# A change to a kernel

A Trainium2 kernel in Tile for eight cores. Each change is traced through the code before it is run; then its result is given, and at the end why.

## The inputs

From the reference program:

~~~python
kernel_name = 'mk_macaron_d1_jaxref_r8_f149ac'
_drawn_inputs = setup_float32
def setup_float32(seed: int=0):
    np.random.seed(seed)
    _w = jnp.asarray
    def _L0_attn_setup():
        import jax, jax.numpy as jnp
        import numpy as np
        H = 512
        D = H // 4
        key = jax.random.key(0)
        k1, k2, k3, k4, k5 = jax.random.split(key, 5)
        x = jax.random.normal(k1, (4, 512, H), dtype=jnp.float32)
        s_in = 1.0 / np.sqrt(H)
        Wqkv = jax.random.normal(k2, (H, 3 * D), dtype=jnp.float32) * s_in
        bqkv = jax.random.normal(k3, (3 * D,), dtype=jnp.float32) * 0.01
        Wo = jax.random.normal(k4, (D, H), dtype=jnp.float32) * (1.0 / np.sqrt(D))
        bo = jax.random.normal(k5, (H,), dtype=jnp.float32) * 0.01
        return {'x': x, 'Wqkv': Wqkv, 'bqkv': bqkv, 'Wo': Wo, 'bo': bo}
    _L0_attn_in = _L0_attn_setup()
    def _L0_ffn_setup():
        import jax, jax.numpy as jnp
        import numpy as np
        TOP_K = 2
        key = jax.random.key(0)
        k0, k1, k2 = jax.random.split(key, 3)
        B, S, D, H, E = (4, 256, 512, 512, 8)
        sc = 1.0 / np.sqrt(D).astype(np.float32)
        x = jax.random.normal(k0, (B, S, D), dtype=jnp.float32)
        W_gate = jax.random.normal(k1, (D, E), dtype=jnp.float32) * sc
        b_gate = jnp.zeros((E,), dtype=jnp.float32)
        W_e = jax.random.normal(k2, (E, D, H), dtype=jnp.float32) * sc
        b_e = jnp.zeros((E, H), dtype=jnp.float32)
        return {'x': x, 'W_gate': W_gate, 'b_gate': b_gate, 'W_e': W_e, 'b_e': b_e}
    _L0_ffn_in = _L0_ffn_setup()
    _d = {'L0_attn_x': _L0_attn_in['x'], 'L0_attn_Wqkv': _L0_attn_in['Wqkv'], 'L0_attn_bqkv': _L0_attn_in['bqkv'], 'L0_attn_Wo': _L0_attn_in['Wo'], 'L0_attn_bo': _L0_attn_in['bo'], 'L0_ffn_W_gate': _L0_ffn_in['W_gate'], 'L0_ffn_b_gate': _L0_ffn_in['b_gate'], 'L0_ffn_W_e': _L0_ffn_in['W_e'], 'L0_ffn_b_e': _L0_ffn_in['b_e']}
    _x0 = _d['L0_attn_x']
    _d['L0_attn_x'] = jax.random.normal(jax.random.fold_in(jax.random.key(0), 1), (4, 256, 512), dtype=_x0.dtype)
    del _x0
    return _d
def setup_float32(seed=0):
    import zlib
    import numpy as np
    out = dict(_drawn_inputs(seed))
    spreads = {'L0_ffn_b_gate': (0.0, 0.1), 'L0_ffn_b_e': (0.0, 0.1)}
    factors = {'L0_attn_bqkv': 2.964, 'L0_attn_bo': 4.171}
    for name, (base, spread) in spreads.items():
        noise = np.random.default_rng([zlib.crc32(name.encode()), seed]).standard_normal(out[name].shape)
        drawn = base * np.exp(spread * noise) if base else spread * noise
        out[name] = jnp.asarray(drawn.astype(out[name].dtype))
    for name, factor in factors.items():
        out[name] = (out[name] * factor).astype(out[name].dtype)
    return out
def setup_inputs():
    return {k: jnp.asarray(v).astype(jnp.bfloat16) for k, v in setup_float32(0).items()}
~~~

## The kernel

This version passes the check below.

~~~python
import concourse.tile as tile
import concourse.bass as bass
from concourse import mybir
from concourse.masks import make_identity
from concourse.libnrt import PhysicalAddress, get_dma_mask_from_physical, logical_to_physical_core_id
BF = mybir.dt.bfloat16
F32 = mybir.dt.float32
AF = mybir.ActivationFunctionType
OP = mybir.AluOpType
AX = mybir.AxisListType
ENG = mybir.EngineType
EPS = 1e-5
PIECES = ((0, 256), (256, 512))
FULL = (0, 1, 4, 2)
NM = 2
MEXP = (0, 1, 4)
H = 512
QSCALE = 1.0 / (128.0 ** 0.5)
def input_shard_spec():
    return {"L0_attn_x": (("core_a", "core_b"), None, None)}
def phys_of(arm, r):
    lg = arm.logical - arm.logical % 8 + r
    return logical_to_physical_core_id(lg % 128, arm.node_id_4)
def kernel(tc, ins, outs):
    nc = tc.nc
    x = ins["L0_attn_x"]
    we = ins["L0_ffn_W_e"]
    be = ins["L0_ffn_b_e"]
    wg = ins["L0_ffn_W_gate"]
    bg = ins["L0_ffn_b_gate"]
    wqkv = ins["L0_attn_Wqkv"]
    bqkv = ins["L0_attn_bqkv"]
    wo = ins["L0_attn_Wo"]
    bo = ins["L0_attn_bo"]
    out = outs[0].rearrange("b (h p) f -> p (b h) f", p=128)
    def after(dma, inst):
        tc.add_manual_dep(dma.ins, inst.ins.name,
                          mybir.DependencyInfo(mybir.DependencyClass.Sync, mybir.DependencyReason.DATA),
                          reason="keep the DMA engines free for the exchange")
    with tc.sbuf_pool(name="sb", bufs=1) as sb, \
         tc.sbuf_pool(name="rb", bufs=6) as rb, \
         tc.psum_pool(name="pf", bufs=3) as pf, \
         tc.psum_pool(name="pr", bufs=NM) as pr, \
         tc.psum_pool(name="pt", bufs=2) as pt, \
         tc.psum_pool(name="pd", bufs=1) as pd, \
         tc.manual_schedule(engines={ENG.PE, ENG.DVE, ENG.Activation, ENG.SP, ENG.Pool}):
        xall = sb.tile([128, 2, 512], BF, name="xall")
        nc.sync.dma_start(out=xall[:, 0], in_=x[0, 0:128])
        nc.sync.dma_start(out=xall[:, 1], in_=x[0, 128:256])
        ones = sb.tile([128, 512], BF, name="ones")
        nc.vector.memset(ones[:], 1.0)
        par_ac = nc.scalar.snap(nc.scalar.partition_id() % 2)
        par_pl = nc.gpsimd.snap(nc.gpsimd.partition_id() % 2)
        par_dv = nc.vector.snap(nc.vector.partition_id() % 2)
        W = [sb.tile([128, 4, 512], BF, name=f"W{e}") for e in range(8)]
        def wsrc(par, j):
            src = par * 4 + j if j < 4 else (j - 4) + 4 - par * 4
            return we[bass.ds(src, 1)].rearrange("o (k p) h -> p (o k) h", p=128)
        wgs = sb.tile([128, 4, 8], BF, name="wgs")
        nc.sync.dma_start(out=wgs[:], in_=wg.rearrange("(k p) e -> p k e", p=128), allow_slow_non_contiguous=True)
        bgb = sb.tile([128, 8], BF, name="bgb")
        nc.sync.dma_start(out=bgb[:], in_=bg.rearrange("(o e) -> o e", o=1).to_broadcast([128, 8]))
        w0 = wsrc(par_ac, 0)
        nc.scalar.dma_start(out=W[0][:, 0:2], in_=w0[:, 0:2])
        nc.scalar.dma_start(out=W[0][:, 2:4], in_=w0[:, 2:4])
        nc.scalar.preload_act_table_set("natural_log_exp_and_others")
        par_sp = nc.sync.snap(nc.sync.partition_id() % 2)
        wos = sb.tile([128, 512], BF, name="wos")
        br1 = sb.tile([128, 512], BF, name="br1")
        br2 = sb.tile([128, 2, 512], BF, name="br2")
        w1, w2, w3 = (wsrc(par_sp, j) for j in (1, 2, 3))
        nc.sync.dma_start(out=W[1][:, 0:2], in_=w1[:, 0:2])
        nc.sync.dma_start(out=W[1][:, 2:4], in_=w1[:, 2:4])
        nc.sync.dma_start(out=br1[0:128:32, :], in_=be[bass.ds(par_sp * 4, 4)])
        nc.sync.dma_start(out=W[2][:, 0:2], in_=w2[:, 0:2])
        nc.sync.dma_start(out=W[2][:, 2:4], in_=w2[:, 2:4])
        bq = sb.tile([128, 3], BF, name="bq")
        nc.sync.dma_start(out=bq[:], in_=bqkv.rearrange("(j p) -> p j", p=128), allow_slow_non_contiguous=True)
        nc.sync.dma_start(out=W[3][:, 0:2], in_=w3[:, 0:2])
        nc.sync.dma_start(out=wos[:], in_=wo[:, :])
        nc.sync.dma_start(out=W[3][:, 2:4], in_=w3[:, 2:4])
        bob = sb.tile([128, 512], BF, name="bob")
        nc.sync.dma_start(out=bob[:], in_=bo.rearrange("(o f) -> o f", o=1).to_broadcast([128, 512]))
        boT = sb.tile([128, 4], BF, name="boT")
        nc.sync.dma_start(out=boT[:], in_=bo.rearrange("(k p) -> p k", p=128), allow_slow_non_contiguous=True)
        wq = sb.tile([128, 4, 384], BF, name="wq")
        nc.sync.dma_start(out=wq[:], in_=wqkv.rearrange("(k p) f -> p k f", p=128))
        nc.sync.dma_start(out=br2[0:96:32, 0, :], in_=be[bass.ds(par_sp * 4, 3)])
        nc.sync.dma_start(out=br2[96:97, 0, :], in_=be[bass.ds(4 - par_sp * 4, 1)])
        nc.sync.dma_start(out=br2[0:1, 1, :], in_=be[bass.ds(par_sp * 4 + 3, 1)])
        nc.sync.dma_start(out=br2[32:128:32, 1, :], in_=be[bass.ds(5 - par_sp * 4, 3)])
        nc.sync.dma_start(out=W[4][:], in_=wsrc(par_sp, 4))
        ident = sb.tile([128, 128], BF, name="ident")
        make_identity(nc, ident[:])
        cst = sb.tile([128, 2], F32, name="cst")
        nc.gpsimd.memset(cst[:, 0:1], -0.5)
        nc.gpsimd.memset(cst[:, 1:2], 0.5)
        bg4 = sb.tile([128, 8], BF, name="bg4")
        nc.gpsimd.tensor_scalar(bg4[:], bgb[:], 0.25, None, OP.mult)
        recv = sb.tile([128, 512], BF, name="recv")
        kv = sb.tile([128, 2, 128], BF, name="kv")
        kvr = sb.tile([128, 2, 128], BF, name="kvr")
        gat = [sb.tile([128, 8, b - a], BF, name=f"gat{a}") for a, b in PIECES]
        y_part = sb.tile([128, 512], BF, name="y_part")
        Mr = sb.tile([128, 512], BF, name="Mr")
        vwr = sb.tile([128, 512], BF, name="vwr")
        dmy = pd.tile([128, 512], F32, name="dmy", tag="dmy")
        def warm(n, N=512):
            for i in range(n):
                nc.tensor.matmul(dmy[:, 0:N], lhsT=ones[:, 0:128], rhs=ones[:, 0:N], start=True, stop=True)
        def stats(src, tag):
            st = sb.tile([128, 6], F32, name=f"st{tag}")
            mv = sb.tile([128, 2], F32, name=f"mv{tag}")
            nc.vector.bn_stats(st[:], src)
            nc.vector.bn_aggr(mv[:], st[:])
            return mv
        def center(src, mv, tag):
            xc = sb.tile([128, 512], BF, name=f"xc{tag}")
            for h in range(2):
                nc.vector.tensor_scalar(xc[:, 256 * h:256 * h + 256], src[:, 256 * h:256 * h + 256], mv[:, 0:1], None, OP.subtract)
            return xc
        def powers(ss, eps, signs, tag):
            v0 = sb.tile([128, 1], F32, name=f"v0{tag}")
            lv = sb.tile([128, 1], F32, name=f"lv{tag}")
            nc.gpsimd.tensor_scalar(v0[:], ss[:, 0:1], eps, None, OP.add)
            nc.scalar.activation(lv[:], ss[:, 1:2], AF.Ln, bias=v0[:])
            rs = []
            for i in signs:
                rs.append(sb.tile([128, 1], F32, name=f"rs{tag}{len(rs)}"))
                nc.scalar.activation(rs[-1][:], lv[:], AF.Exp, scale=0.5 * i)
            return rs
        def transpose_pe(xc):
            tps = []
            for h in range(2):
                tp = pt.tile([128, 2, 128], BF, name="tp")
                for k in range(2):
                    c = 128 * (2 * h + k)
                    nc.tensor.transpose(tp[:, k], xc[:, c:c + 128], ident[:])
                tps.append(tp)
            return tps
        def evac_T(tps, tag, engines):
            t = [sb.tile([128, 2, 128], BF, name=f"xT{tag}_{h}") for h in range(2)]
            for h in range(2):
                if engines[h] == "v":
                    nc.vector.tensor_copy(t[h][:], tps[h][:])
                else:
                    nc.scalar.copy(t[h][:], tps[h][:])
            return t
        def diag(col, f, tag):
            dg = sb.tile([128, 128], BF, name=f"dg{tag}")
            nc.vector.tensor_scalar(dg[:], ident[:], col, f, OP.mult, OP.mult)
            return dg
        def spread_pe(dg):
            bp = pt.tile([128, 128], F32, name="bp", tag="tp")
            nc.tensor.matmul(bp[:], lhsT=ones[:, 0:128], rhs=dg[:], start=True, stop=True)
            return bp
        def gate_pe(xT):
            lp = pt.tile([128, 8], F32, name="lp", tag="tp")
            for k in range(4):
                nc.tensor.matmul(lp[:], lhsT=xT[k // 2][:, k % 2], rhs=wgs[:, k], start=(k == 0), stop=(k == 3))
            return lp
        def gate_mask(lp, rs, std, tag):
            lg = sb.tile([128, 8], F32, name=f"lg{tag}")
            nc.vector.scalar_tensor_tensor(lg[:], bg4[:], std, lp if tag == "c" else lp[:], OP.mult, OP.add)
            m8 = sb.tile([128, 8], F32, name=f"m8{tag}")
            nc.vector.max(m8[:], lg[:])
            nc.vector.memset(m8[:, 2:8], 3.0e38)
            mr = sb.tile([128, 8], F32, name=f"mr{tag}")
            nc.vector.match_replace(mr[:], m8[:], lg[:], -3.0e38)
            mk = sb.tile([128, 8], F32, name=f"mk{tag}")
            for g in range(2):
                if g == 1 and tag != "c":
                    continue
                off = par_dv * 4 if g == 0 else 4 - par_dv * 4
                nc.vector.tensor_scalar(mk[:, 4 * g:4 * g + 4], mr[:, bass.ds(off, 4)], -1.0e38, rs, OP.is_le, OP.mult)
            return mk
        xsrc = {s: xall[:, bass.ds(par_dv if s == 0 else 1 - par_dv, 1), :].rearrange("p o f -> p (o f)") for s in (0, 1)}
        mv, xc, rs, xT, mk, sT = {}, {}, {}, {}, {}, {}
        def center1(s):
            sm = sb.tile([128, 2], F32, name=f"sm{s}")
            xc[s] = sb.tile([128, 512], BF, name=f"xc{s}")
            for h in range(2):
                cs = slice(256 * h, 256 * h + 256)
                nc.vector.tensor_scalar(xc[s][:, cs], xsrc[s][:, cs], 1.0 / H, 0.0, OP.mult, OP.add, accum_out=sm[:, h:h + 1])
            for h in range(2):
                cs = slice(256 * h, 256 * h + 256)
                nc.vector.tensor_scalar(xc[s][:, cs], xsrc[s][:, cs], sm[:, 0:1], sm[:, 1:2], OP.subtract, OP.subtract)
        def powers1(s):
            mv[s] = stats(xsrc[s], s)
            ve = sb.tile([128, 1], F32, name=f"ve{s}")
            rs[s] = sb.tile([128, 2], F32, name=f"rs{s}")
            nc.gpsimd.tensor_scalar(ve[:], mv[s][:, 1:2], 16.0, 16.0 * EPS, OP.mult, OP.add)
            nc.gpsimd.tensor_tensor(rs[s][:], ve[:].to_broadcast([128, 2]), cst[:, 0:2], OP.pow)
        units = [(0, 1), (0, 0), (1, 1), (2, 1), (3, 1), (1, 0), (2, 0), (3, 0)]
        psu, done = {}, {}
        def bank(u):
            if u not in psu:
                pool, tag = (pr, "res") if u in (3, 4) else (pd, "dmy") if u == 5 else (pf, "ps")
                psu[u] = pool.tile([128, 512], F32, name="psu", tag=tag)
            return psu[u]
        def main1(u, ks=range(4)):
            e, s = units[u]
            o = bank(u)
            for k in ks:
                done[u] = done.get(u, 0) + 1
                nc.tensor.matmul(o[:], lhsT=xT[s][k // 2][:, k % 2], rhs=W[e][:, k], start=(done[u] == 1), stop=(done[u] == 5))
        def bias1(us):
            for u in us:
                e, s = units[u]
                o = bank(u)
                done[u] = done.get(u, 0) + 1
                nc.tensor.matmul(o[:], lhsT=sT[s][32 * e:32 * e + 1, :], rhs=br1[32 * e:32 * e + 1, :], start=(done[u] == 1), stop=(done[u] == 5))
        xr = sb.tile([128, 512], F32, name="xr")
        yacc = sb.tile([128, 512], BF, name="yacc")
        sx = sb.tile([128, 1], F32, name="sx")
        sr = sb.tile([128, 1], F32, name="sr")
        sr6 = sb.tile([128, 1], F32, name="sr6")
        r7 = sb.tile([128, 512], BF, name="r7")
        def evac1(u):
            e, s = units[u]
            if u == 0:
                nc.scalar.activation(yacc[:], psu[u][:], AF.Relu, scale=mk[s][:, e:e + 1])
                return
            if u == 7:
                nc.scalar.activation(r7[:], psu[u][:], AF.Relu, scale=mk[s][:, e:e + 1], accum_out=sr[:])
                return
            r = rb.tile([128, 512], BF, name="r")
            if u == 6:
                nc.scalar.activation(r[:], psu[u][:], AF.Relu, scale=mk[s][:, e:e + 1], accum_out=sr6[:])
                return r
            nc.scalar.activation(r[:], psu[u][:], AF.Relu, scale=mk[s][:, e:e + 1])
            if s == 1:
                nc.vector.tensor_tensor(y_part[:] if u == 4 else yacc[:], yacc[:], r[:], OP.add)
            return r
        def sT_make(dg, tag):
            bp = spread_pe(dg)
            t = sb.tile([128, 128], BF, name=f"sT{tag}")
            nc.scalar.copy(t[:], bp[:])
            return t
        warm(7)
        center1(1)
        tps1 = transpose_pe(xc[1])
        center1(0)
        xT[1] = evac_T(tps1, 1, "aa")
        powers1(1)
        powers1(0)
        main1(0, (0, 1))
        tps0 = transpose_pe(xc[0])
        main1(0, (2, 3))
        xT[0] = evac_T(tps0, 0, "aa")
        dg1 = diag(rs[1][:, 1:2], 0.25, 1)
        main1(1)
        lp1 = gate_pe(xT[1])
        mk[1] = gate_mask(lp1, rs[1][:, 0:1], rs[1][:, 1:2], 1)
        dg0 = diag(rs[0][:, 1:2], 0.25, 0)
        main1(2)
        sT[1] = sT_make(dg1, 1)
        lp0 = gate_pe(xT[0])
        mk[0] = gate_mask(lp0, rs[0][:, 0:1], rs[0][:, 1:2], 0)
        main1(3)
        sT[0] = sT_make(dg0, 0)
        main1(5, (0, 1))
        bias1([0, 2, 3, 4])
        main1(5, (2, 3))
        main1(4)
        bias1([1, 5, 6, 7])
        wosc = sb.tile([128, 512], BF, name="wosc")
        wom = sb.tile([128, 1], F32, name="wom")
        nc.vector.tensor_scalar(wosc[:], wos[:], 1.0 / H, 0.0, OP.mult, OP.add, accum_out=wom[:])
        bqf = sb.tile([128, 3], F32, name="bqf")
        nc.gpsimd.tensor_copy(bqf[:], bq[:])
        bqb = sb.tile([128, 128], BF, name="bqb")
        nc.gpsimd.tensor_scalar(bqb[:], ones[:, 0:128], bqf[:, 0:1], QSCALE, OP.mult, OP.mult)
        womb = sb.tile([128, 1], BF, name="womb")
        nc.gpsimd.tensor_copy(womb[:], wom[:])
        nc.vector.tensor_scalar(wosc[:], wos[:], wom[:], None, OP.subtract)
        woTp = pt.tile([128, 4, 128], BF, name="woTp", tag="tp")
        for k in range(4):
            nc.tensor.transpose(woTp[:, k], wosc[:, 128 * k:128 * k + 128], ident[:])
        for u in (0, 2, 3, 4):
            evac1(u)
        woT = sb.tile([128, 4, 128], BF, name="woT")
        nc.vector.tensor_copy(woT[:], woTp[:])
        r1 = evac1(1)
        r5 = evac1(5)
        main1(6)
        bsp = pt.tile([128, 4], F32, name="bsp", tag="tp")
        nc.tensor.matmul(bsp[:], lhsT=ones[:, 0:128], rhs=boT[:], start=True, stop=True)
        main1(7)
        bm = sb.tile([128, 1], F32, name="bm")
        bsj = sb.tile([128, 4], F32, name="bsj")
        boTc = sb.tile([128, 4], F32, name="boTc")
        with tc.collective(replica_groups=[list(range(8))], shared_outs=[recv[:], kvr[:], vwr[:], Mr[:]] + [g[:] for g in gat], sems=4 + 2 * len(PIECES)) as cc:
            def pair_send(dst, src, sem):
                for arm in tc.SwitchCoreId([ENG.Pool], n=128):
                    pdst = phys_of(arm, (arm.logical % 8) ^ 1)
                    pa = PhysicalAddress.from_phys(pdst)
                    mask = get_dma_mask_from_physical(arm.pa.phys, pdst)
                    cc.remote_dma(dst, src, remote_sem=cc.sems[sem], pid=pa.pnc, routing_id=pa.rid, dma_engine_mask=mask)
                    cc.wait_inc(cc.sems[sem], bin(mask).count("1"), acquire=[dst])
            pair_send(recv[:], y_part[:], 0)
            nc.vector.tensor_tensor(xr[:], xsrc[0], r1[:], OP.add)
            rr = sb.tile([128, 512], BF, name="rr")
            nc.vector.tensor_tensor(rr[:], recv[:], r5[:], OP.add)
            r6 = evac1(6)
            nc.vector.scalar_tensor_tensor(xr[:], xr[:], 1.0, rr[:], OP.mult, OP.add, accum_out=sx[:])
            nc.scalar.activation(bsj[:], bsp[:], AF.Copy, scale=1.0 / H, accum_out=bm[:])
            nc.gpsimd.tensor_scalar(boTc[:], boT[:], bm[:], None, OP.subtract)
            s67 = sb.tile([128, 1], F32, name="s67")
            nc.gpsimd.tensor_tensor(s67[:], sx[:], sr6[:], OP.add)
            evac1(7)
            r67 = sb.tile([128, 512], BF, name="r67")
            for h in range(2):
                cs = slice(256 * h, 256 * h + 256)
                q = nc.vector.tensor_tensor(r67[:, cs], r6[:, cs], r7[:, cs], OP.add)
            after(nc.sync.dma_start(out=W[5][:], in_=wsrc(par_sp, 5)), q)
            m1 = sb.tile([128, 1], F32, name="m1")
            nc.gpsimd.tensor_scalar(m1[:], sr[:], s67[:], 1.0 / H, OP.add, OP.mult)
            xr7 = sb.tile([128, 512], F32, name="xr7")
            nc.gpsimd.tensor_tensor(xr7[:], xr[:], r67[:], OP.add)
            Mp = [pr.tile([128, 512], F32, name="res") for e in range(NM)]
            Ms = [sb.tile([128, 512], BF, name=f"M{e}") for e in range(NM)]
            def Mpart(e, *ks):
                for k in ks:
                    nc.tensor.matmul(Mp[e][:], lhsT=woT[:, k], rhs=W[e][:, k], start=(k == 0), stop=(k == 3))
            Mpart(0, 0, 1, 2, 3)
            nc.scalar.copy(Ms[0][:], Mp[0][:])
            xcb = sb.tile([128, 512], BF, name="xcb")
            junk = sb.tile([128, 512], BF, name="junk")
            ss1 = sb.tile([128, 2], F32, name="ss1")
            for h in range(2):
                cs = slice(256 * h, 256 * h + 256)
                nc.vector.scalar_tensor_tensor(xcb[:, cs], xr[:, cs], m1[:], r67[:, cs], OP.subtract, OP.add)
                nc.scalar.activation(junk[:, cs], xcb[:, cs], AF.Square, scale=(1.0 / H) ** 0.5, accum_out=ss1[:, h:h + 1])
            (rsb,) = powers(ss1, EPS, (-1,), "b")
            m1b = sb.tile([128, 1], F32, name="m1b")
            nc.gpsimd.tensor_scalar(m1b[:], bm[:], m1[:], None, OP.add)
            Mpart(1, 0, 1, 2)
            tps = []
            for h in range(2):
                tp = pt.tile([128, 2, 128], BF, name="tp")
                for k in range(2):
                    c = 128 * (2 * h + k)
                    nc.tensor.transpose(tp[:, k], xcb[:, c:c + 128], ident[:])
                tps.append(tp)
                if h == 0:
                    Mpart(1, 3)
            x2T = evac_T(tps, "b", "vv")
            kvq = pf.tile([128, 3, 128], F32, name="kvq", tag="ps")
            kvw = sb.tile([128, 2, 128], F32, name="kvw")
            qw = sb.tile([128, 128], F32, name="qw")
            def qkv(i, c, ks=range(4)):
                for k in ks:
                    nc.tensor.matmul(kvq[:, i], lhsT=wq[:, k, c:c + 128], rhs=x2T[k // 2][:, k % 2], start=(k == 0 and i != 1), stop=(k == 3 and i != 0))
            for ks in ((0, 1), (2, 3)):
                qkv(0, 128, ks)
                qkv(1, 256, ks)
            xT2 = sb.tile([128, 4, 128], BF, name="xT2")
            def xT2_make(k):
                nc.vector.tensor_scalar(xT2[:, k], x2T[k // 2][:, k % 2], boTc[:, k:k + 1], None, OP.add)
            xT2_make(0)
            xT2_make(1)
            nc.scalar.copy(kvw[:], kvq[:, 0:2])
            ps2 = {}
            def early(e, *ks):
                if e not in ps2:
                    ps2[e] = pr.tile([128, 512], F32, name="res") if e < NM else pd.tile([128, 512], F32, name="res4", tag="dmy")
                for k in ks:
                    nc.tensor.matmul(ps2[e][:], lhsT=xT2[:, k], rhs=W[e][:, k], start=(k == 0), stop=False)
            early(0, 0, 1)
            dgb = diag(rsb[:, 0:1], 1.0, "b")
            rbc = spread_pe(dgb)
            xT2_make(2)
            xT2_make(3)
            qkv(2, 0)
            nc.scalar.activation(qw[:], kvq[:, 2], AF.Copy, scale=QSCALE)
            Gp = pt.tile([128, 8], F32, name="Gp", tag="tp")
            for k in range(4):
                nc.tensor.matmul(Gp[:], lhsT=woT[:, k], rhs=wgs[:, k], start=(k == 0), stop=(k == 3))
            Gs = sb.tile([128, 8], BF, name="Gs")
            nc.scalar.copy(Gs[:], Gp[:])
            nc.scalar.copy(Ms[1][:], Mp[1][:])
            early(0, 2, 3)
            nc.vector.tensor_tensor(kv[:], kvw[:], rbc[:].rearrange("p (o k) -> p o k", o=1).to_broadcast([128, 2, 128]), OP.mult)
            pair_send(kvr[:], kv[:], 1)
            vb = [sb.tile([128, 128], BF, name=f"vb{t}") for t in range(2)]
            nc.vector.tensor_scalar(vb[0][:], kv[:, 1], bqf[:, 2:3], None, OP.add)
            qT = sb.tile([128, 128], BF, name="qT")
            nc.vector.tensor_tensor(qT[:], qw[:], rbc[:], OP.mult)
            vw = [sb.tile([128, 512], BF, name="vw"), vwr]
            vwp = pf.tile([128, 512], F32, name="vwp", tag="ps")
            nc.tensor.matmul(vwp[:], lhsT=vb[0][:], rhs=wosc[:], start=True, stop=True)
            nc.scalar.copy(vw[0][:], vwp[:])
            pair_send(vwr[:], vw[0][:], 3)
            pair_send(Mr[:], Ms[0][:], 2)
            Vx = []
            def Vx_make(t):
                tp = pt.tile([128, 128], BF, name="tpV", tag="tp")
                nc.tensor.transpose(tp[:], vb[t][:], ident[:])
                Vx.append(sb.tile([128, 128], BF, name=f"Vx{t}"))
                nc.scalar.copy(Vx[t][:], tp[:])
            Vx_make(0)
            sp = pf.tile([128, 256], F32, name="sp", tag="ps")
            for t, src in ((0, kv), (1, kvr)):
                nc.tensor.matmul(sp[:, 128 * t:128 * t + 128], lhsT=qT[:], rhs=src[:, 0], start=True, stop=False)
                nc.tensor.matmul(sp[:, 128 * t:128 * t + 128], lhsT=bqb[:], rhs=src[:, 0], start=False, stop=True)
            nc.vector.tensor_scalar(vb[1][:], kvr[:, 1], bqf[:, 2:3], None, OP.add)
            nm = sb.tile([128, 1], F32, name="nm")
            smax = nc.vector.tensor_reduce(nm[:], sp[:], AX.X, OP.max, negate=True)
            for j in (6, 7):
                after(nc.sync.dma_start(out=W[j][:], in_=wsrc(par_sp, j)), smax)
            x1c = sb.tile([128, 512], F32, name="x1c")
            def x1c_make(h):
                cs = slice(256 * h, 256 * h + 256)
                nc.vector.scalar_tensor_tensor(x1c[:, cs], xr7[:, cs], m1b[:], bob[:, cs], OP.subtract, OP.add)
            x1c_make(0)
            Vx_make(1)
            P = sb.tile([128, 256], BF, name="P")
            ssum = sb.tile([128, 1], F32, name="ssum")
            nc.scalar.activation(P[:], sp[:], AF.Exp, bias=nm[:], scale=1.0, accum_out=ssum[:])
            early(1, 0, 1, 2, 3)
            PT = []
            for t in range(2):
                tp = pt.tile([128, 128], BF, name="tpP", tag="tp")
                nc.tensor.transpose(tp[:], P[:, 128 * t:128 * t + 128], ident[:])
                PT.append(sb.tile([128, 128], BF, name=f"PT{t}"))
                (nc.scalar.copy if t else nc.vector.tensor_copy)(PT[t][:], tp[:])
            early(4, 0, 1)
            rinv = sb.tile([128, 1], F32, name="rinv")
            nc.vector.reciprocal(rinv[:], ssum[:])
            x1c_make(1)
            Up = pf.tile([128, 128], F32, name="Up", tag="ps")
            oph = [pf.tile([128, 256], F32, name=f"op{h}", tag="ps") for h in range(2)]
            def attend(o, rhs):
                for t in range(2):
                    nc.tensor.matmul(o[:], lhsT=PT[t][:], rhs=rhs[t], start=(t == 0), stop=(t == 1))
            attend(oph[0], [v[:, 0:256] for v in vw])
            attend(Up, [v[:] for v in Vx])
            attend(oph[1], [v[:, 256:512] for v in vw])
            early(4, 2)
            Us = sb.tile([128, 128], BF, name="Us")
            nc.scalar.activation(Us[:], Up[:], AF.Copy, scale=rinv[:])
            uTp = pf.tile([128, 128], BF, name="uTp", tag="ps")
            nc.tensor.transpose(uTp[:], Us[:], ident[:])
            uT = sb.tile([128, 128], BF, name="uT")
            xcc = sb.tile([128, 512], BF, name="xcc")
            ss2 = sb.tile([128, 2], F32, name="ss2")
            for h in range(2):
                cs = slice(256 * h, 256 * h + 256)
                nc.vector.scalar_tensor_tensor(xcc[:, cs], oph[h][:], rinv[:], x1c[:, cs], OP.mult, OP.add)
                nc.scalar.activation(junk[:, cs], xcc[:, cs], AF.Square, scale=(16.0 / H) ** 0.5, accum_out=ss2[:, h:h + 1])
            stdc, rsc = powers(ss2, 16.0 * EPS, (1, -1), "c")
            tps = []
            for h in range(2):
                tp = pt.tile([128, 2, 128], BF, name="tp")
                for k in range(2):
                    c = 128 * (2 * h + k)
                    nc.tensor.transpose(tp[:, k], xcc[:, c:c + 128], ident[:])
                tps.append(tp)
                if h == 0:
                    early(4, 3)
            x3T = [sb.tile([128, 2, 128], BF, name=f"xTc_{h}") for h in range(2)]
            nc.vector.tensor_copy(uT[:], uTp[:])
            nc.vector.tensor_copy(x3T[0][:], tps[0][:])
            nc.vector.tensor_copy(x3T[1][:], tps[1][:])
            x2 = [sb.tile([128, b - a], F32, name=f"x2{a}") for a, b in PIECES]
            def x2_make(h):
                cs = slice(256 * h, 256 * h + 256)
                nc.vector.scalar_tensor_tensor(x2[h][:], oph[h][:], rinv[:], x1c[:, cs], OP.mult, OP.add)
            x2_make(0)
            dgc = diag(stdc[:], 0.25, "c")
            rsum2 = sb.tile([128, PIECES[0][1]], BF, name="rsum2")
            rsum = sb.tile([128, 512], BF, name="rsum")
            (a0, b0), (a1, b1) = PIECES
            UNITS = {e: (e, 0, 512) for e in FULL}
            UNITS.update({u: (u, a0, b0) for u in (3, 5, 6, 7)})
            UNITS.update({u: (u - 8, a1, b1) for u in (11, 13, 14, 15)})
            BANKS = {6: (pt, "tp"), 7: (pt, "tp"), 13: (pr, "res"), 14: (pr, "res"), 15: (pd, "dmy")}
            ROWS = {0: (0, 0), 1: (1, 0), 2: (2, 0), 4: (3, 0), 3: (0, 1), 5: (1, 1), 6: (2, 1), 7: (3, 1)}
            def bank2(u):
                if u not in ps2:
                    pool, tag = BANKS.get(u, (pf, "ps"))
                    ps2[u] = pool.tile([128, 512], F32, name="ps2", tag=tag)
                return ps2[u]
            cnt2 = {e: 5 for e in MEXP}
            def add2(u, l, r):
                e, a, b = UNITS[u]
                cnt2[u] = cnt2.get(u, 0) + 1
                nc.tensor.matmul(bank2(u)[:, a:b], lhsT=l, rhs=r, start=(cnt2[u] == 1), stop=(cnt2[u] in (5, 6)))
            def main2(u, ks=range(4)):
                e, a, b = UNITS[u]
                for k in ks:
                    add2(u, x3T[k // 2][:, k % 2], W[e][:, k, a:b])
            def bias2(us):
                for u in us:
                    e, a, b = UNITS[u]
                    i, g = ROWS[e]
                    add2(u, sTc[32 * i:32 * i + 1, :], br2[32 * i:32 * i + 1, g, a:b])
            held = {}
            def evac2(u):
                e, a, b = UNITS[u]
                n = (b - a) // 2
                halves = [(slice(c, c + n), slice(c - a, c - a + n)) for c in (a, a + n)]
                r = rb.tile([128, b - a], BF, name="r" if u in FULL else "r2" if u < 8 else "r3")
                if u == 1:
                    x2_make(1)
                    nc.vector.tensor_scalar(r[:], bank2(u)[:], mkc[:, 1:2], 0.0, OP.mult, OP.max)
                    for t in x2:
                        nc.gpsimd.tensor_scalar(t[:], t[:], m2[:], None, OP.add)
                elif u == 15:
                    for cs, rc in halves:
                        nc.scalar.activation(r[:, rc], bank2(u)[:, cs], AF.Relu, scale=mkc[:, e:e + 1])
                else:
                    nc.scalar.activation(r[:], bank2(u)[:, a:b], AF.Relu, scale=mkc[:, e:e + 1])
                if u == 0:
                    held[0] = r
                elif u in FULL:
                    nc.vector.tensor_tensor(rsum[:], held[0][:] if u == 1 else rsum[:], r[:], OP.add)
                    if u == FULL[-1]:
                        for t, (c, d) in zip(x2, PIECES):
                            nc.gpsimd.tensor_tensor(t[:], t[:], rsum[:, c:d], OP.add)
                elif u == 3:
                    held[3] = r
                elif u in (5, 6):
                    nc.vector.tensor_tensor(rsum2[:], held[3][:] if u == 5 else rsum2[:], r[:], OP.add)
                    if u == 6:
                        for cs, rc in halves:
                            nc.vector.tensor_tensor(x2[0][:, rc], x2[0][:, rc], rsum2[:, rc], OP.add)
                elif e == 7:
                    for cs, rc in halves:
                        nc.vector.tensor_tensor(gat[u // 8][:, 0, rc], x2[u // 8][:, rc], r[:, rc], OP.add)
                else:
                    for cs, rc in halves:
                        nc.vector.tensor_tensor(x2[1][:, rc], x2[1][:, rc], r[:, rc], OP.add)
            def collect(p):
                a, b = PIECES[p]
                groups = [(range(0, 1), None), (range(1, 4), 4 + 2 * p), (range(4, 8), 5 + 2 * p)]
                for arm in tc.SwitchCoreId([ENG.Pool, ENG.SP], n=128):
                    r_ = arm.logical % 8
                    p0 = phys_of(arm, 0)
                    for ranks, sem in groups:
                        lo, hi = ranks[0], ranks[-1] + 1
                        if r_ != 0:
                            if r_ in ranks:
                                pa = PhysicalAddress.from_phys(p0)
                                mask = get_dma_mask_from_physical(arm.pa.phys, p0)
                                cc.remote_dma(gat[p][:, r_], gat[p][:, 0], remote_sem=cc.sems[sem], pid=pa.pnc, routing_id=pa.rid, dma_engine_mask=mask)
                        else:
                            tot = sem and sum(bin(get_dma_mask_from_physical(phys_of(arm, q), p0)).count("1") for q in ranks if q)
                            if sem:
                                cc.wait_inc(cc.sems[sem], tot, acquire=[gat[p][:, lo:hi]])
                            nc.sync.dma_start(out=out[:, lo:hi, a:b], in_=gat[p][:, lo:hi])
            def Muse(e):
                nc.tensor.matmul(ps2[e][:], lhsT=uT[:], rhs=Mr[:] if e == 4 else Ms[e][:], start=False, stop=False)
            Muse(0)
            Muse(1)
            lpm = pt.tile([128, 16], F32, name="lpm", tag="tp")
            for k in range(4):
                nc.tensor.matmul(lpm[:, 0:8], lhsT=xT2[:, k], rhs=wgs[:, k], start=(k == 0), stop=False)
            nc.tensor.matmul(lpm[:, 0:8], lhsT=uT[:], rhs=Gs[:], start=False, stop=True)
            nc.tensor.matmul(lpm[:, 8:9], lhsT=uT[:], rhs=womb[:], start=True, stop=True)
            main2(2, (0, 1))
            bpc = spread_pe(dgc)
            Muse(4)
            main2(2, (2,))
            sTc = sb.tile([128, 128], BF, name="sTc")
            nc.scalar.copy(sTc[:], bpc[:])
            mkc = gate_mask(lpm[:, 0:8], rsc[:], stdc[:], "c")
            m2 = sb.tile([128, 1], F32, name="m2")
            nc.vector.tensor_tensor(m2[:], lpm[:, 8:9], m1b[:], OP.add)
            bias2([0, 1, 4, 2])
            main2(2, (3,))
            for u in FULL:
                evac2(u)
            main2(3)
            main2(5)
            bias2([3, 5, 6, 7, 13, 14, 15, 11])
            evac2(3)
            evac2(5)
            for u in (6, 7):
                main2(u)
                evac2(u)
            collect(0)
            for u in (11, 13, 14, 15):
                main2(u)
                evac2(u)
            collect(1)
~~~

## The check

Each version is built for the chip and then run in the instruction-level simulator with its race detector on. The run must end, and the outputs must be finite and agree with the reference within bounds. A version can fail by a data race, a semaphore race, a deadlock, NaN or inf, wrong values, a read of memory that it has not written, or a refusal by the build. The simulator fills memory that was never written with NaN and refuses most reads of bytes that still belong to an earlier tile. Tile gives a tile its slot at its first write; tiles of one tag take their slots in the order in which the code first writes them, while other ready work may be reordered; a deadlock over slots is found when the kernel is built.

## Change 1, to the kernel above

~~~diff
--- before.py
+++ after.py
@@ -478,15 +478,17 @@
             BANKS = {6: (pt, "tp"), 7: (pt, "tp"), 13: (pr, "res"), 14: (pr, "res"), 15: (pd, "dmy")}
             ROWS = {0: (0, 0), 1: (1, 0), 2: (2, 0), 4: (3, 0), 3: (0, 1), 5: (1, 1), 6: (2, 1), 7: (3, 1)}
             def bank2(u):
+                if u == 5:
+                    return ps2[3][:, b0:2 * b0]
                 if u not in ps2:
                     pool, tag = BANKS.get(u, (pf, "ps"))
                     ps2[u] = pool.tile([128, 512], F32, name="ps2", tag=tag)
-                return ps2[u]
+                a, b = UNITS[u][1:]
+                return ps2[u][:, a:b]
             cnt2 = {e: 5 for e in MEXP}
             def add2(u, l, r):
-                e, a, b = UNITS[u]
                 cnt2[u] = cnt2.get(u, 0) + 1
-                nc.tensor.matmul(bank2(u)[:, a:b], lhsT=l, rhs=r, start=(cnt2[u] == 1), stop=(cnt2[u] in (5, 6)))
+                nc.tensor.matmul(bank2(u), lhsT=l, rhs=r, start=(cnt2[u] == 1 and u != 5), stop=(cnt2[u] in (5, 6) and u != 3))
             def main2(u, ks=range(4)):
                 e, a, b = UNITS[u]
                 for k in ks:
@@ -504,14 +506,14 @@
                 r = rb.tile([128, b - a], BF, name="r" if u in FULL else "r2" if u < 8 else "r3")
                 if u == 1:
                     x2_make(1)
-                    nc.vector.tensor_scalar(r[:], bank2(u)[:], mkc[:, 1:2], 0.0, OP.mult, OP.max)
+                    nc.vector.tensor_scalar(r[:], bank2(u), mkc[:, 1:2], 0.0, OP.mult, OP.max)
                     for t in x2:
                         nc.gpsimd.tensor_scalar(t[:], t[:], m2[:], None, OP.add)
                 elif u == 15:
                     for cs, rc in halves:
-                        nc.scalar.activation(r[:, rc], bank2(u)[:, cs], AF.Relu, scale=mkc[:, e:e + 1])
+                        nc.scalar.activation(r[:, rc], bank2(u)[:, rc], AF.Relu, scale=mkc[:, e:e + 1])
                 else:
-                    nc.scalar.activation(r[:], bank2(u)[:, a:b], AF.Relu, scale=mkc[:, e:e + 1])
+                    nc.scalar.activation(r[:], bank2(u), AF.Relu, scale=mkc[:, e:e + 1])
                 if u == 0:
                     held[0] = r
                 elif u in FULL:
~~~

### Trace

**1. Hunks in the diff's order.**
- `bank2`: unit 5 no longer takes a tile from `pf` tag `"ps"`. It returns `ps2[3][:, b0:2 * b0]`. Every other unit now returns a slice `[:, a:b]` instead of the tile.
- `add2`: the output is `bank2(u)` without a further slice. `start` is never set for u = 5, and `stop` is never set for u = 3.
- `evac2`, u == 1: reads `bank2(u)`, now already an access pattern.
- `evac2`, u == 15: slices with `rc` instead of `cs`.
- `evac2`, all others: reads `bank2(u)` directly.
- No semaphore, SBUF tile or DMA changes.

**2. Names and shapes in `bank2`.** `(a0, b0), (a1, b1) = PIECES` gives b0 = 256, and no later line in `kernel` rebinds `b0`. Unit 5 therefore gets fp32 columns 256..511 of a [128, 512] tile, bytes 1024..2047 of one 2 KiB bank. `UNITS[5]` is (5, 0, 256), so the moving operand is `W[5][:, k, 0:256]`, 256 columns, and the bias row is `br2[32:33, 1, 0:256]`. Both match the 256-wide output. `UNITS[3]` is (3, 0, 256), so unit 3 writes columns 0..255, disjoint from unit 5. For `FULL` units a, b = 0, 512. For 11, 13, 14, 15 the slice is 256:512, as before. Shapes agree.

**3. Does `ps2[3]` exist when unit 5 asks?** The calls are `main2(3)`, then `main2(5)`. The first `add2(3, ...)` runs `ps2[u] = pool.tile(...)`, so the key is set. `evac2(5)` comes later still. There is no KeyError.

**4. Does unit 5 without `start` add to stale data?** TensorE program order, kept by `tc.manual_schedule(engines={ENG.PE, ...})`:
- unit 3, k = 0: count 1, `start=True`, columns 0..255, 128 partitions.
- unit 3, k = 1..3: counts 2..4, no flags.
- unit 5, k = 0: count 1, `start` false because u == 5, columns 256..511.
- unit 5, k = 1..3: counts 2..4.
- `bias2([3, 5, ...])`: unit 3 count 5, start false, stop false; unit 5 count 5, stop true.

The Trainium skill (PSUM, the four rules) says a first matmul clears the written bits of the whole 2 KiB bank over the quadrants it writes, whichever bytes it covers. All four quadrants are covered here. Unit 5's k = 0 finds clear bits in columns 256..511, overwrites and sets them, and k = 1..3 add. The question of stale data in those columns is closed by that clear.

**5. Does any later `start` wipe a partial sum in this bank?** After unit 3's k = 0, a start in this bank would need another count of 1. Within `bias2([3, 5, 6, 7, 13, 14, 15, 11])`, units 6, 7, 13, 14, 15 and 11 do begin with count 1 and `start=True`, but each has a tile of its own: `pt`, `pt`, `pr`, `pr`, `pd`, `pf`. Live tiles do not share a bank. Unit 3's bias has count 5, so it adds. Both sums have five terms: four k steps and the bias.

**6. Is the missing `stop` on unit 3 a problem?** Its last matmul has stop false, and the group's closing stop sits on unit 5's columns. The Trainium skill (PSUM) says `last_mm` has no effect on the bits. Could the checker object? The printed kernel has this form in `qkv`: `start=(k == 0 and i != 1), stop=(k == 3 and i != 0)`. Slice 0 opens, slice 1 closes, and `kvw` then reads slice 0, whose own last matmul has no stop. The flag pattern is the same, interleaving included, and this version passes with it. A refusal particular to units 3 and 5 finds no support.

**7. PSUM bank conflict between ScalarE and TensorE.** `evac2(3)` reads columns 0..255 by `nc.scalar.activation(r[:], bank2(u), AF.Relu, ...)`. The unit 5 bias writes columns 256..511 of the same bank shortly after the unit 3 bias. If the read waited only for unit 3's bias, the two could collide. Both biases are traced before `evac2(3)`, and the dependency tracking between two engines within a tensor goes by bank, not by column. The read therefore waits for the last TensorE write there, unit 5's bias. From then on no TensorE instruction writes that tile: `main2(6)`, `main2(7)` and the upper pieces use others. `evac2(5)` is a second ScalarE read in the same queue. No open pair remains.

**8. Slots of `pf` (3 banks, tag `"ps"`).** First writes near the end are `op0`, `Up`, `op1` (in `attend` order), `uTp`, `ps2[2]`, `ps2[3]`, `ps2[11]`; the separate unit 5 tile between the last two is gone.
- `ps2[2]` needs a tile released by `uT`'s copy, `Us` or `x2_make(0)`, all traced before `main2(2, (0, 1))`.
- `ps2[3]` needs at most `x2_make(1)`, traced in `evac2(1)`, or `evac2(2)`, both ahead of `main2(3)`.
- `ps2[11]` is first written at the end of `bias2`. Live then is only `ps2[3]`; `uTp`, `op0`, `op1` and `ps2[2]` have their last readers traced earlier.

Before the change 3, 5 and 11 filled all three slots; now 3 and 11 take two. Does the longer life of `ps2[3]`, now until `evac2(5)`, block anyone? No `pf` tile is first written after `ps2[11]`. No cycle arises.

**9. The evacuation slices.** For u = 15, `bank2(15)` is `ps2[15][:, 256:512]`. `halves` has n = 128 and a = 256: `cs` = 256:384 and 384:512, `rc` = 0:128 and 128:256. Slicing the pattern by `rc` gives physical columns 256:384 and 384:512, the same bytes as before. Slicing a pattern again is already used in `xsrc[s][:, cs]`. For u = 1, `bank2(1)` is `ps2[1][:, 0:512]` and `r` is [128, 512]. For u = 5, `r` is [128, 256] from columns 256..511 with scale `mkc[:, 5:6]`; it goes into `rsum2` with `held[3]`. Column origin does not matter there, because both are piece 0 results in `rb` tiles.

**10. Units seeded earlier.** `cnt2 = {e: 5 for e in MEXP}` gives units 0, 1 and 4 count 6 at the bias: start false, stop true, as before. Unit 2 runs counts 1..5 over its split calls and stops at its last. The added conditions alter only 3 and 5.

**11. Weighing.** No fault was found. The riskiest new access is unit 5's first matmul, writing without `start` into columns 256..511 of unit 3's bank. It is closed by unit 3's `start=True` on the same bank and quadrants, earlier in TensorE order. Next is ScalarE's read of unit 3 beside unit 5's bias write, closed by the bias being traced first and by per-bank tracking. The forecast is that the version passes.

Verdict before the run: it passes the check (chance of passing: 93 in 100).

### Result

The version failed with a data race.

~~~text
concourse.bass_interp.WorkerRaceCondition: Worker process crashed during simulation: 1 (exit code 1), 2 (exit code 1), 3 (exit code 1), 4 (exit code 1), 5 (exit code 1), 6 (exit code 1), 7 (exit code 1), 8 (exit code 1)
Worker 1 raised bass_rust.PsumBankConflict: PSUM bank conflict (core 0): PE WRITE(ps2_1648) and the earlier PE WRITE(ps2_1648) both use PSUM bank 2, partitions 0-31, and nothing orders them: the earlier instruction is PE instruction #316 and engine PE is only synchronized with PE instructions through #284. PSUM collision: two Tensor Engine matmuls from different row tiles (stationary operands at SBUF partitions 0 and 32, tiling mode 32x128) write the same PSUM bank quadrant (partitions 0-127 and 0-127) without ordering. The PE array runs different row tiles of one tiling mode concurrently; on  [cut]
Prior Instruction I-1657 :  PE Matmult wait:S[DMAHW4_88]>=48 out=[dt.float32@ps2_1648_set:[[512, 128], [1, 256]]] in=[dt.bfloat16@br2_144_set+512:[[1024, 1], [1, 256]], dt.bfloat16@sTc_1613_set:[[128, 1], [1, 128]]] start_tensor_calc=False stop_tensor_calc=False tile_size=(32, 128) tile_position=(0, 0) ldweights=False  update:S[PE_88]++1 layer=timed_kernel
Current Instruction I-1658 :  PE Matmult wait:S[DMAHW5_88]>=48 out=[dt.float32@ps2_1648_set+256:[[512, 128], [1, 256]]] in=[dt.bfloat16@br2_144_set+33280:[[1024, 1], [1, 256]], dt.bfloat16@sTc_1613_set+4096:[[128, 1], [1, 128]]] start_tensor_calc=False stop_tensor_calc=True tile_size=(32, 128) tile_position=(32, 0) ldweights=False  update:S[PE_88]++1 layer=timed_kernel
Prior Instruction Traceback:
File "kernel.py", line 579, in kernel
bias2([3, 5, 6, 7, 13, 14, 15, 11])
File "kernel.py", line 500, in bias2
add2(u, sTc[32 * i:32 * i + 1, :], br2[32 * i:32 * i + 1, g, a:b])
File "kernel.py", line 491, in add2
E
~~~

## Trying a fix

PE instruction #316, the prior one, is unit 3's bias: br2 and sTc at partition 0, tile_position (0, 0). The current one is unit 5's bias at (32, 0), since `ROWS` holds `3: (0, 1)` and `5: (1, 1)`. Different row tiles run concurrently, and PE is synchronized only through #284. Returning `ps2[3][:, b0:2 * b0]` for unit 5 put both writes in bank 2; disjoint columns do not help. The message is cut after "on". A repair that keeps the shared bank can give both biases one row tile. With four rows per plane, plane 0 can hold units 0, 1, 2, 3 and plane 1 units 6, 7, 4, 5, so 3 and 5 both start at partition 96. Only the loads and `ROWS` change. No other pair in the `bias2` calls shares a bank; `qkv` uses all rows.

~~~diff
--- before.py
+++ after.py
@@ -86,8 +86,7 @@
         wq = sb.tile([128, 4, 384], BF, name="wq")
         nc.sync.dma_start(out=wq[:], in_=wqkv.rearrange("(k p) f -> p k f", p=128))
-        nc.sync.dma_start(out=br2[0:96:32, 0, :], in_=be[bass.ds(par_sp * 4, 3)])
-        nc.sync.dma_start(out=br2[96:97, 0, :], in_=be[bass.ds(4 - par_sp * 4, 1)])
-        nc.sync.dma_start(out=br2[0:1, 1, :], in_=be[bass.ds(par_sp * 4 + 3, 1)])
-        nc.sync.dma_start(out=br2[32:128:32, 1, :], in_=be[bass.ds(5 - par_sp * 4, 3)])
+        nc.sync.dma_start(out=br2[0:128:32, 0, :], in_=be[bass.ds(par_sp * 4, 4)])
+        nc.sync.dma_start(out=br2[0:64:32, 1, :], in_=be[bass.ds(6 - par_sp * 4, 2)])
+        nc.sync.dma_start(out=br2[64:128:32, 1, :], in_=be[bass.ds(4 - par_sp * 4, 2)])
         nc.sync.dma_start(out=W[4][:], in_=wsrc(par_sp, 4))
         ident = sb.tile([128, 128], BF, name="ident")
@@ -477,5 +476,5 @@
             UNITS.update({u: (u - 8, a1, b1) for u in (11, 13, 14, 15)})
             BANKS = {6: (pt, "tp"), 7: (pt, "tp"), 13: (pr, "res"), 14: (pr, "res"), 15: (pd, "dmy")}
-            ROWS = {0: (0, 0), 1: (1, 0), 2: (2, 0), 4: (3, 0), 3: (0, 1), 5: (1, 1), 6: (2, 1), 7: (3, 1)}
+            ROWS = {0: (0, 0), 1: (1, 0), 2: (2, 0), 3: (3, 0), 6: (0, 1), 7: (1, 1), 4: (2, 1), 5: (3, 1)}
             def bank2(u):
                 if u == 5:
~~~

Both biases now use row tile 96, so queue order separates their writes. Every row of `sTc` holds the same values, so changing the row leaves the factor alone. The plane 1 loads start at expert 4 or 0 and at 6 or 2, two rows each, within the eight of `be`. No space is added and one DMA disappears. The remaining risk is ScalarE's read of unit 3 beside unit 5's write, which per-bank tracking should order. Chance of passing: 90 in 100.

The patched version passed the check.

The run confirms that the pair in one bank is accepted once both biases start at partition 96; the patched version was not run on a chip. The patch cures the fault and keeps the shared bank. "No other pair in the `bias2` calls shares a bank" holds within each call: across them, units 13, 14 and 15 reuse the banks of 0, 1 and 4 after evacuation.

## Why change 1 failed

The deciding rule is that two matmuls from different row tiles of one tiling mode must not write one bank and quadrant without ordering. It comes from the message and from the Trainium skill (PSUM, bank collisions), which reports error 1004 measured on trn2 at four or more fp32 columns per matmul. Before the change each unit took its own `pool.tile`, hence its own bank while it was live.

On a chip the 256 columns of each bias would be harmed too if the two overlap.

The trace in hindsight. Step 7 asked about a bank conflict only between ScalarE and TensorE, and closed with "No open pair remains". The TensorE pair was never examined. Steps 4 and 5 leaned on TensorE program order and looked only at `start` clears. That order carries the full-height k matmuls, but does not keep apart concurrent writes from different row tiles.

The printed `ROWS` line and the one-row slice `sTc[32 * i:32 * i + 1, :]`, read beside the new shared bank, were enough to show the collision.

Step 6's comparison with `qkv` covers the flags only: those operands span 128 partitions, so there is no second row tile. Step 8 also misnames a release: `uTp` is first written before `ps2[2]` and takes the slot of `Up` freed by `Us`, so `Us` is not what frees a slot for `ps2[2]`. The slot count still holds. Step 11 repeated the gap by ranking the ScalarE read next.

To carry over. When a change lets two accumulations share a PSUM bank, list the start partition and row count of every stationary operand writing it. Back-to-back matmuls from different row tiles of one tiling mode can collide in one bank and quadrant even on disjoint columns, and TensorE queue order does not separate them.
